# A change to a kernel

A Trainium2 kernel in raw Bass. Each change is traced through the code before it is run; then its result is given, and at the end why.

## The inputs

The reference program's inputs, by name, type and shape:

~~~text
L0_attn_x: float32 [16, 512, 128]
L0_attn_Wq: float32 [128, 128]
L0_attn_bq: float32 [128]
L0_attn_Wk: float32 [128, 128]
L0_attn_bk: float32 [128]
L0_attn_Wv: float32 [128, 128]
L0_attn_bv: float32 [128]
L0_attn_Wo: float32 [128, 128]
L0_attn_bo: float32 [128]
L0_attn_relative_k: float32 [255, 8]
L0_attn_relative_v: float32 [255, 8]
L0_ffn_router_w: float32 [128, 8]
L0_ffn_router_b: float32 [8]
L0_ffn_w1: float32 [8, 128, 256]
L0_ffn_b1: float32 [8, 256]
L0_ffn_w2: float32 [8, 256, 128]
L0_ffn_b2: float32 [8, 128]
L0_ffn_sw1: float32 [2, 128, 256]
L0_ffn_sb1: float32 [2, 256]
L0_ffn_sw2: float32 [2, 256, 128]
L0_ffn_sb2: float32 [2, 128]
~~~

## The kernel

This version passes the check below. Parts that the changes do not touch are left out, as marked.

~~~python
import math
from contextlib import ExitStack
import numpy as np
import concourse.bass as bass
from concourse import mybir
F32 = mybir.dt.float32
F16 = mybir.dt.float16
U32 = mybir.dt.uint32
U8 = mybir.dt.uint8
ALU = mybir.AluOpType
ACT = mybir.ActivationFunctionType
AX_X = mybir.AxisListType.X
P = 128
B, L, D = 16, 512, 128
H, DK = 16, 8
MAX_LEN = 128
NE, NS, HID = 8, 2, 256
EXPERTS = NS + NE
LN_EPS = 1e-5
SCALE = float(np.float32(1.0) / np.sqrt(DK).astype(np.float32))
PAIRS = B // 2
TOK = 2 * L
QT = 4
QUADS = 8
ROWS = QT * QUADS
STEPS = L // ROWS
# ... lines 27 to 29 left out
RK_COLS = 2 * L - QT
RV_COLS = (L - ROWS) + L
# ... lines 32 to 42 left out
FAR_COLS = (RT - FAR) * P
KEYS = L + FAR_COLS
START = 1
W_SCALE = 64.0
# ... lines 47 to 50 left out
IDENT = 36
# ... lines 52 to 55 left out
CHUNKS = 2 * EXPERTS
IN_PAIR = 5
def chunk_in(pair, s, first_step):
    n = pair * IN_PAIR + s - first_step
    return n if first_step <= s < first_step + IN_PAIR and n < CHUNKS else None
OWN = {(0, 1): "values0", (1, 0): "values1"}
FIRST_LOADS = {1: (0, 0), 2: (0, 1), 3: (0, 2), 11: (1, 0), 12: (1, 1), 13: (1, 2)}
# ... lines 63 to 69 left out
def attention_ffn(nc, x, w_qkv, cols, rows, wo_t, bo, rk_win, rv_win, rw, rb, w1, w2, b2,
                  sw1, sw2, sb2, b1_cols, consts, rel_scratch, out):
    with ExitStack() as ctx:
        def sb(name, shape, dt=F32):
            return ctx.enter_context(nc.sbuf_tensor(name, shape, dt))
        def sem(name):
            return ctx.enter_context(nc.semaphore(name))
# ... lines 77 to 81 left out
        m4, iota8, ident = const[:, M4:M4 + 4], const[:, IOTA:IOTA + NE], const[:, IDENT:IDENT + P]
# ... lines 83 to 85 left out
        w_qkv_s = sb("w_qkv_s", [P, 3, D])
        wq_s, wk_s, wv_s = (w_qkv_s[:, i, :] for i in range(3))
        wo_s = sb("wo_s", [P, D])
        cols_s, rows_s = sb("cols_s", [P, 3]), sb("rows_s", [P, 3, D])
# ... lines 90 to 92 left out
        bo_row = sb("bo_row", [P, D])
        rk_split = sb("rk_split", [REL_K, RK_COLS], F16)
        rw_s = sb("rw_s", [P, NE])
        rw_split = sb("rw_split", [P, 2, NE], F16)
        rb_row = sb("rb_row", [P, NE])
        w1_h, w1_l = (sb(n, [P, EXPERTS, HID], F16) for n in ("w1_h", "w1_l"))
        w2_h, w2_l = (sb(n, [P, EXPERTS, 2, D], F16) for n in ("w2_h", "w2_l"))
        b1_s = sb("b1_s", [P, EXPERTS, 2])
        b2_s = sb("b2_s", [EXPERTS, D])
        half_pow = sb("half_pow", [P, 8])
        e_const = sb("e_const", [P, TPB])
        settled, settled_rows = sb("settled", [P, 1]), sb("settled_rows", [P, 4])
        stats = sb("stats", [P, 8, 6])
        mv = sb("mv", [P, 8, 2])
# ... lines 107 to 113 stand in the diff
        keys = [sb(f"keys{i}", [P, 8 * KEYS], F16) for i in range(2)]
        k_both = [a[:, 0:4 * KEYS].rearrange("p (h b c) -> p h b c", h=2, b=2) for a in keys]
        k_hi = [a[:, 4 * KEYS:6 * KEYS].rearrange("p (b c) -> p b c", b=2) for a in keys]
        k_swap = [a[:, 6 * KEYS:8 * KEYS].rearrange("p (b c) -> p b c", b=2) for a in keys]
        v_s = sb("v_s", [P, 8, D])
        v_far = sb("v_far", [P, 2, RT - FAR, D])
# ... lines 120 to 125 stand in the diff
        rv_step = sb("rv_step", [P, RT, ROWS * DK])
        neg_max = sb("neg_max", [P, QUADS])
        row_sum = [sb(f"row_sum{i}", [P, STEPS * QUADS]) for i in range(2)]
        inv_all = sb("inv_all", [P, 2, PAIRS * STEPS * QUADS], F16)
        head_rows, head_scaled = sb("head_rows", [P, 2, H]), sb("head_scaled", [P, 2, H])
        probs = sb("probs", [P, QUADS, L])
        probs_t = [sb(f"probs_t{i}", [P, QUADS, RT, P]) for i in range(2)]
        w1_s = attn_t[:, 3 * TOK:3 * TOK + EXPERTS * HID].rearrange("p (e h) -> p e h", e=EXPERTS)
        w2_s = attn_t[:, 3 * TOK + EXPERTS * HID:3 * TOK + 2 * EXPERTS * HID].rearrange("p (e k d) -> p e k d", e=EXPERTS, k=2)
        rk3 = probs[0:REL_K, 5:7, :].rearrange("p a c -> p (a c)")[:, 0:RK_COLS]
        v_masked = sb("v_masked", [P, 2 * ROWS, 4])
# ... lines 137 to 143 stand in the diff
        x1 = q_f[:, 0:TPB * D].rearrange("p (t d) -> p t d", d=D)
        free = keys[0][:].bitcast(F32)
        acc = free[:, 0:8 * D].rearrange("p (s t d) -> p s t d", s=2, t=TPB)
        h_t = free[:, 8 * D:8 * D + 2 * L].rearrange("p (s c) -> p s c", s=2)
# ... lines 148 to 157 left out
        chosen = sb("chosen", [P, TPB, EXPERTS])
        pick = sb("pick", [P, TPB, 2, NE])
        neg_mean, shift = sb("neg_mean", [P, TPB]), sb("shift", [P, TPB])
        comb = sb("comb", [P, 2, TPB, EXPERTS])
        comb_split = sb("comb_split", [P, TPB, 3, 32], F16)
        comb_t = sb("comb_t", [3 * 32, L], F16)
        b2_split = sb("b2_split", [3 * 32, D], F16)
        split = keys[0][:, 8 * L:12 * L].rearrange("p (a s c) -> p a s c", a=2, s=2)
        h_hi, h_lo = split[:, 0], split[:, 1]
        halves = probs_t[0][:].rearrange("p q r c -> p (q r c)").bitcast(F16).rearrange("p (a s k c) -> p a s k c", a=2, s=SLOTS, k=2)
# ... lines 168 to 174 stand in the diff
        first_q_landed, first_k_landed, rk_high = sem("first_q_landed"), sem("first_k_landed"), sem("rk_high")
        x_batch_landed = sem("x_batch_landed")
        var_ready, rstd_ready, xn_ready, xn_tr = sem("var_ready"), sem("rstd_ready"), sem("xn_ready"), sem("xn_tr")
        xn_t_ready, proj_done, hi_ready = sem("xn_t_ready"), sem("proj_done"), sem("hi_ready")
        q_ready, k_ready, nat_ready = sem("q_ready"), sem("k_ready"), sem("nat_ready")
        nat_tr, q_split_low, v_ready = sem("nat_tr"), sem("q_split_low"), sem("v_ready")
        dve_link, ln_link, inv_link = sem("dve_link"), sem("ln_link"), sem("inv_link")
        k_low_ready, q_low_ready, v_far_ready = sem("k_low_ready"), sem("q_low_ready"), sem("v_far_ready")
        q_split_ready, q_rel_tr = sem("q_split_ready"), sem("q_rel_tr")
        q_rel_ready = sem("q_rel_ready")
        stat_ready, rv_landed = sem("stat_ready"), sem("rv_landed")
        score_done, max_done, exp_done, inv_done = sem("score_done"), sem("max_done"), sem("exp_done"), sem("inv_done")
        tr_done, evac_act, evac_dve = sem("tr_done"), sem("evac_act"), sem("evac_dve")
        av_done, rel_reduced, step_link = sem("av_done"), sem("rel_reduced"), sem("step_link")
        rel_tr, rel_t_ready = sem("rel_tr"), sem("rel_t_ready")
        rel_stored = (sem("rel_stored_even"), sem("rel_stored_odd"))
        rel_landed, rel_nat_tr, o_ready, wo_done = sem("rel_landed"), sem("rel_nat_tr"), sem("o_ready"), sem("wo_done")
        inv_t_done, pool_link = sem("inv_t_done"), sem("pool_link")
        spread_ready = sem("spread_ready")
        ffn_link, x1_var, x1_rstd = sem("ffn_link"), sem("x1_var"), sem("x1_rstd")
        hn_ready, hn_tr, h_ready = sem("hn_ready"), sem("hn_tr"), sem("h_ready")
        h_low, hid_high, hid_low = sem("h_low"), sem("hid_high"), sem("hid_low")
        gate_done, gap_ready, comb_ready = sem("gate_done"), sem("gap_ready"), sem("comb_ready")
        comb_tr, comb_t_ready, bias_done, bias_added = sem("comb_tr"), sem("comb_t_ready"), sem("bias_done"), sem("bias_added")
        up_done, gelu_done, down_done, y_used = sem("up_done"), sem("gelu_done"), sem("down_done"), sem("y_used")
        final_ready, stored = sem("final_ready"), sem("stored")
        LOADS = 5
        W_LOADS = 6
        FFN_LOADS = 7
        SETUP_FIRST, SETUP_DVE = 6, 9
# ... lines 205 to 211 stand in the diff
        counted = (bias_added, h_low, hid_high, inv_link, q_copies_landed, k_copies_landed, x_batch_landed, av_done, bias_done, comb_ready, comb_t_ready, comb_tr,
                   evac_act, evac_dve, exp_done, ffn_link, final_ready, gap_ready, gate_done,
# ... lines 214 to 216 left out
                   stat_ready, step_link, stored, tr_done, up_done, pool_link, spread_ready, inv_t_done,
                   wo_done, x1_rstd, x1_var, y_used)
        counted_back = (down_done, hid_low)
# ... lines 220 to 225 stand in the diff
                sp.dma_start(dst, src).then_inc(loaded, 16)
            def load_w(dst, src):
                sp.dma_start(dst, src).then_inc(w_loaded, 16)
            def load_ffn(dst, src):
                sp.dma_start(dst, src).then_inc(ffn_loaded, 16)
            x_rows = x.rearrange("(n t p) d -> n p t d", t=8, p=P)
            sp.dma_start(x_pair[:], x_rows[0, :, :, :]).then_inc(x_landed, 16)
            load(const[:], consts)
            load(w_qkv_s[:], w_qkv)
            load(cols_s[:], cols)
# ... lines 236 to 241 left out
                sp.sem_inc(semaphore, START)
            for semaphore in counted_back:
                sp.sem_inc(semaphore, SLOTS)
            def load_weights(s):
                if s == 1:
                    load_w(w1_s[:, 0:NS, :], sw1.rearrange("e d h -> d e h"))
                    load_w(w1_s[:, NS:, :], w1.rearrange("e d h -> d e h"))
                if s in (2, 3):
                    k = s - 2
                    load_w(w2_s[:, 0:NS, k, :], sw2[:, k * P:(k + 1) * P, :].rearrange("e h d -> h e d"))
                    load_w(w2_s[:, NS:, k, :], w2[:, k * P:(k + 1) * P, :].rearrange("e h d -> h e d"))
                if s == 4:
                    load_ffn(wo_s[:], wo_t)
                    load_ffn(rw_s[:], rw)
                    for dst, src in ((bo_row, bo), (rb_row, rb)):
                        load_ffn(dst[:], src.partition_broadcast(P))
                    load_ffn(b1_s[:], b1_cols)
                    load_ffn(b2_s[0:NS, :], sb2)
                    load_ffn(b2_s[NS:, :], b2)
            def value_window(pair, s):
                blocks = rv_win[:, ROWS * DK * s:ROWS * DK * s + RT * P * DK].rearrange("p (t c) -> p t c", t=RT)
                sp.wait_ge(av_done, START + pair * STEPS + s)
                sp.dma_start(rv_step[:], blocks[:, :, 0:ROWS * DK]).then_inc(rv_landed, 16)
            def store_rel(pair, row, s):
                sp.wait_ge(rel_t_ready, START + pair * STEPS + s + 1)
                for half in range(2):
                    cols = slice((2 * s + half) * P, (2 * s + half + 1) * P)
                    sp.dma_start(rel_scratch[bass.ds(row, 32), cols], rel_t[32 * half:32 * half + 32, s % 2, :]).then_inc(rel_stored[s % 2], 16)
            def first_queries(cols, landed):
                def part(rows):
                    return rows.rearrange("p (b c) -> p b c", b=2)[:, :, cols]
                sp.wait_ge(hi_ready, START + 2)
                for half in range(2):
# ... lines 275 to 290 stand in the diff
                for half in range(2):
# ... lines 292 to 301 stand in the diff
                    for piece, source in enumerate((k_hi[parity], k_lo)):
                        sp.dma_start(k_both[parity][64 * piece:64 * piece + 64, half, b, :], source[64 * half:64 * half + 64, b, :]).then_inc(k_copies_landed, 16)
                    sp.dma_start(k_swap[parity][64 - 64 * half:128 - 64 * half, b, :], k_hi[parity][64 * half:64 * half + 64, b, :]).then_inc(k_copies_landed, 16)
            def pair_windows(pair, parity, first, ahead):
                row = sp.snap(sp.to_reg(pair * 32))
# ... lines 307 to 310 left out
                for s in range(STEPS):
# ... lines 312 to 315 left out
                    if s >= 3:
                        store_rel(pair, row, s - 3)
# ... lines 318 to 325 left out
                    if not ahead and s in FIRST_LOADS:
                        b, part = FIRST_LOADS[s]
                        if part == 0:
                            if b == 0:
                                sp.wait_ge(q_split_low, START + PAIRS * 2)
# ... lines 331 to 343 left out
            rel_rows = rel_scratch.rearrange("(b h) (t p d) -> b t p h d", h=H, p=P, d=DK)
# ... lines 345 to 358 left out
            def load_next(b):
                sp.wait_ge(rel_nat_tr, START + b)
# ... lines 361 to 371 stand in the diff
                pair_windows(2 * i + 2, 0, False, True)
            pair_windows(PAIRS - 1, 1, False, False)
            value_window(PAIRS - 1, STEPS - 1)
            row_last = sp.snap(sp.to_reg((PAIRS - 1) * 32))
            for s in range(STEPS - 3, STEPS):
                store_rel(PAIRS - 1, row_last, s)
            for half in rel_stored:
                sp.wait_ge(half, START + PAIRS * STEPS * 16)
# ... lines 380 to 387 left out
        def _(pool):
# ... lines 389 to 391 left out
            nc.gpsimd.memset(comb[:], 1.0 / NS / W_SCALE).then_inc(setup_pool, 1)
            nc.gpsimd.memset(chosen[:], 1.0 / NS).then_inc(setup_pool, 1)
# ... lines 394 to 396 left out
            nc.gpsimd.memset(per_scale[:], 1.0 / W_SCALE).then_inc(setup_pool, 1)
            nc.gpsimd.memset(comb_split[:], 0.0).then_inc(setup_pool, 1)
            nc.gpsimd.memset(b2_split[:], 0.0).then_inc(setup_pool, 1)
# ... lines 400 to 403 left out
            def normalised(pair):
                pool.wait_ge(rstd_ready, START + pair + 1)
                for t in range(8):
                    nc.gpsimd.tensor_scalar(x_pair[:, t, :], x_pair[:, t, :], mv[:, t, 0:1], rstd[:, t:t + 1],
                                            ALU.subtract, ALU.mult).then_inc(xn_ready, 1)
            def low_queries(pair, b):
                pool.wait_ge(hi_ready, START + pair * 4 + 2 + b + 1)
                cols = slice(b * L, (b + 1) * L)
                nc.gpsimd.tensor_tensor(q_lo[:, cols], q_f[:, cols], q_hi[:, cols], ALU.subtract).then_inc(q_low_ready, 1)
            def split_low(pair, b):
                pool.wait_ge(q_split_ready, START + pair * 2 + b + 1)
                natural = q_nat[:, b, :].rearrange("p (l h d) -> p h l d", l=QT, d=DK)
                nc.gpsimd.tensor_tensor(q_split[:, b, :, 2, :, :], natural, q_split[:, b, :, 0, :, :], ALU.subtract).then_inc(q_split_low, 1)
            def far_values(pair, b):
                pool.wait_ge(v_ready, START + pair * 2 + b + 1)
                nc.gpsimd.tensor_tensor(v_far[:, b, :, :], v_s[:, b * RT + FAR:b * RT + RT, :],
                                        rv_last_row[:].unsqueeze(1).broadcast_to([P, RT - FAR, D]), ALU.add).then_inc(v_far_ready, 1)
            def spread_high(s):
                rows = q_twice[:].rearrange("p a (b c) -> p (a b) c", b=2)[:, :, s * ROWS:(s + 1) * ROWS]
                nc.gpsimd.tensor_tensor(stat_hi[s % 2][:].rearrange("p a b q (l h) -> p (a b) (q l) h", h=DK),
                                        rows.unsqueeze(3).broadcast_to([P, 4, ROWS, DK]),
                                        mask8h[:].unsqueeze(1).unsqueeze(1).broadcast_to([P, 4, ROWS, DK]), ALU.mult).then_inc(stat_ready, 1)
            def spread_low(s):
                for odd in range(2):
                    rows = q_lo_pair[:, odd, :].rearrange("p (b q o l) -> p b o q l", b=2, o=2, l=QT)[:, :, odd, s * DUOS:(s + 1) * DUOS, :]
                    out = stat_lo[s % 2][:].rearrange("p b (q o) (l h) -> p b o q l h", o=2, h=DK)[:, :, odd, :, :, :]
                    for b in range(2):
                        last = nc.gpsimd.tensor_tensor(out[:, b, :, :, :], rows[:, b, :, :].unsqueeze(3).broadcast_to([P, DUOS, QT, DK]),
                                                       mask8h[:].unsqueeze(1).unsqueeze(1).broadcast_to([P, DUOS, QT, DK]), ALU.mult)
                    last.then_inc(stat_ready, 1)
            def spread_relative(s):
                quads = q_rel[:, s * QUADS:(s + 1) * QUADS, :, :].rearrange("k q g h -> k (q g) h")
                nc.gpsimd.tensor_tensor(
                    stat_rel[s % 2][:].rearrange("k q g l h -> k (q g) l h"),
                    quads.unsqueeze(2).broadcast_to([REL_K, QUADS * 4, QT, DK]),
                    mask4h[0:REL_K].unsqueeze(1).broadcast_to([REL_K, QUADS * 4, QT, DK]), ALU.mult).then_inc(stat_ready, 1)
            def deviations_after(b):
                pool.wait_ge(x1_var, START + b + 1)
                nc.gpsimd.tensor_tensor(var_eps[:, 0:TPB], mv[:, 0:TPB, 1], eps[:], ALU.add).then_inc(pool_link, 1)
                nc.gpsimd.tensor_tensor(neg_mean[:], mv[:, 0:TPB, 0], minus_one[:], ALU.mult).then_inc(pool_link, 1)
# ... lines 444 to 446 left out
                nc.gpsimd.tensor_tensor(shift[:], neg_mean[:], rstd[:, 0:TPB], ALU.mult).then_inc(x1_rstd, 1)
            def gate_exponentials(b):
                pool.wait_ge(gap_ready, START + b * 2 + 2)
                nc.gpsimd.tensor_tensor(e_pair[:, :, 1], e_const[:], gap[:], ALU.pow).then_inc(pool_link, 1)
                pool.wait_ge(pool_link, START + b * POOL_LINKS + 4)
# ... lines 452 to 457 stand in the diff
                else:
                    pool.wait_ge(q_copies_landed, START + (pair + 1) * COPIES * 16)
                for s in range(STEPS):
                    if first and s == GROUP_STEPS:
                        pool.wait_ge(q_copies_landed, START + COPIES * 16)
# ... lines 463 to 472 left out
                            pool.wait_ge(q_rel_ready, START + pair * 4 + 4)
                        spread_relative(s)
# ... lines 475 to 480 stand in the diff
                    if ahead and s == 14:
                        split_low(pair + 1, 0)
# ... lines 483 to 495 left out
            for i in range(PAIRS // 2 - 1):
                pair_steps(2 * i + 1, False, True)
                pair_steps(2 * i + 2, False, True)
            pair_steps(PAIRS - 1, False, False)
            def gate_weights(b, slot):
                pool.wait_ge(pool_link, START + b * POOL_LINKS + 6)
                nc.gpsimd.tensor_tensor(prob2[:], e_pair[:], e_sum[:].unsqueeze(2).broadcast_to([P, TPB, 2]), ALU.mult).then_inc(pool_link, 1)
                pool.wait_ge(pool_link, START + b * POOL_LINKS + 7)
                nc.gpsimd.tensor_tensor(pick[:], pick[:], prob2[:].unsqueeze(3).broadcast_to([P, TPB, 2, NE]), ALU.mult).then_inc(pool_link, 1)
                pool.wait_ge(pool_link, START + b * POOL_LINKS + 8)
                nc.gpsimd.tensor_tensor(chosen[:, :, NS:], pick[:, :, 0, :], pick[:, :, 1, :], ALU.add).then_inc(pool_link, 1)
# ... lines 507 to 509 left out
                nc.gpsimd.tensor_copy(comb_split[:, :, 0:3:2, 0:EXPERTS], chosen[:].unsqueeze(2).broadcast_to([P, TPB, 2, EXPERTS])).then_inc(pool_link, 1)
                pool.wait_ge(pool_link, START + b * POOL_LINKS + 10)
                nc.gpsimd.tensor_tensor(comb_split[:, :, 1, 0:EXPERTS], chosen[:], comb_split[:, :, 0, 0:EXPERTS],
                                        ALU.subtract).then_inc(comb_ready, 1)
# ... lines 514 to 533 left out
        def _(act):
            def rows_t(pair, half, bank):
                act.wait_ge(xn_tr, START + pair * 2 + half + 1)
                nc.scalar.activation(xn_t[:, half * L:(half + 1) * L], ps[:, bank, :], ACT.Copy).then_inc(xn_t_ready, 1)
            def plain_keys(pair, b, bank):
                act.wait_ge(proj_done, START + pair * 6 + b + 1)
                nc.scalar.activation(q_f[:, b * L:(b + 1) * L], ps[:, bank, :], ACT.Copy).then_inc(k_ready, 1)
            def high_keys(pair, parity, b):
                act.wait_ge(k_ready, START + pair * 2 + b + 1)
                plain = q_f[:, b * L:(b + 1) * L]
                nc.scalar.activation(k_hi[parity][:, b, FAR_COLS:KEYS], plain, ACT.Identity, bias=bks_col[:, 0:1])
                nc.scalar.activation(k_hi[parity][:, b, 0:FAR_COLS], plain[:, FAR * P:L], ACT.Identity, bias=bk_far_col[:, 0:1]).then_inc(hi_ready, 1)
            def natural_queries(pair, b, bank):
                act.wait_ge(nat_tr, START + pair * 2 + b + 1)
                nc.scalar.activation(q_nat[:, b, :], ps[:, bank, :], ACT.Copy).then_inc(nat_ready, 1)
            def queries(pair, b, bank):
                act.wait_ge(k_low_ready, START + pair * 2 + b + 1)
                act.wait_ge(proj_done, START + pair * 6 + 2 + b + 1)
                nc.scalar.activation(q_f[:, b * L:(b + 1) * L], ps[:, bank, :], ACT.Identity, bias=bq_col[:, 0:1]).then_inc(q_ready, 1)
            def high_queries(pair, b):
                act.wait_ge(q_ready, START + pair * 2 + b + 1)
                nc.scalar.activation(q_hi[:, b * L:(b + 1) * L], q_f[:, b * L:(b + 1) * L], ACT.Copy).then_inc(hi_ready, 1)
            def first_high_queries(b):
                act.wait_ge(q_ready, START + b + 1)
                nc.scalar.activation(q_hi[:, b * L:(b + 1) * L], q_f[:, b * L:(b + 1) * L], ACT.Copy).then_inc(hi_ready, 1)
            def first_high_keys(b, bank):
                act.wait_ge(proj_done, START + 2 + b + 1)
                nc.scalar.activation(k_hi[0][:, b, FAR_COLS:KEYS], ps[:, bank, :], ACT.Identity, bias=bks_col[:, 0:1]).then_inc(k_ready, 1)
                nc.scalar.activation(k_hi[0][:, b, 0:FAR_COLS], ps[:, bank, FAR * P:L], ACT.Identity, bias=bk_far_col[:, 0:1]).then_inc(hi_ready, 1)
# ... lines 563 to 569 stand in the diff
                act.wait_ge(q_rel_tr, START + pair * 4 + b * 2 + half + 1)
                nc.scalar.activation(q_rel[:, :, b * 2 + half, :], bank_h(bank, 8 * P)[0:REL_K, :].rearrange("k (h q) -> k q h", h=DK),
                                     ACT.Copy).then_inc(q_rel_ready, 1)
            def evacuate(pair, s, j):
                for q in (IN_ROUND * j + 2, IN_ROUND * j + 3):
                    act.wait_ge(tr_done, START + pair * TILES + s * QUADS + q + 1)
                    nc.scalar.activation(probs_t[s % 2][:, q, :, :].rearrange("p r c -> p (r c)"), ps[:, tr_bank(q), :], ACT.Copy).then_inc(evac_act, 1)
# ... lines 577 to 584 left out
            def normalised(b, slot):
                act.wait_ge(x1_rstd, START + b + 1)
                for t in range(TPB):
                    last = nc.scalar.activation(x1[:, t, :], acc[:, slot, t, :], ACT.Identity, bias=shift[:, t:t + 1], scale=rstd[:, t:t + 1])
                last.then_inc(hn_ready, 1)
            def first_h(bank):
                act.wait_ge(hn_tr, START + 1)
                nc.scalar.activation(h_t[:, 0, :], ps[:, bank, :], ACT.Copy).then_inc(h_ready, 1)
                nc.scalar.activation(h_hi[:, 0, :], ps[:, bank, :], ACT.Copy).then_inc(h_ready, 1)
            def score_round(pair, parity, s, j, first, ahead):
# ... lines 595 to 612 left out
                if j == 1:
                    evacuate(pair, s, 0)
                elif s:
# ... lines 616 to 622 stand in the diff
                    high_keys(pair + 1, 1 - parity, j)
                if ahead and j == 1 and s in (12, 13):
                    high_queries(pair + 1, s - 12)
# ... lines 626 to 634 left out
            def prepare_h(b, slot):
                act.wait_ge(hn_tr, START + b + 1)
                nc.scalar.activation(h_t[:, slot, :], ps[:, 0, :], ACT.Copy).then_inc(h_ready, 1)
                nc.scalar.activation(h_hi[:, slot, :], ps[:, 0, :], ACT.Copy).then_inc(h_ready, 1)
            def hidden(b, slot, e):
                n = slot * EXPERTS + e
                act.wait_ge(hid_low, SLOTS + b * EXPERTS + e - SLOTS + 1)
                for k in range(2):
                    act.wait_ge(up_done, START + b * 20 + e * 2 + k + 1)
                    nc.scalar.activation(hid[:, n % SLOTS, k, :], ps[:, up_bank(e, k), :], ACT.Gelu, bias=b1_s[:, e, k:k + 1],
                                         scale=1.0 / W_SCALE).then_inc(gelu_done, 1)
                act.wait_ge(down_done, SLOTS + b * EXPERTS + e - SLOTS + 1)
                act.wait_ge(gelu_done, START + b * 20 + e * 2 + 2)
                nc.scalar.activation(hid_h[:, n % SLOTS, :, :], hid[:, n % SLOTS, :, :], ACT.Copy).then_inc(hid_high, 1)
            def batch(b, slot, ahead):
                for e in range(EXPERTS):
# ... lines 651 to 657 left out
            def prepare_weights(b):
                act.wait_ge(comb_tr, START + b + 1)
                nc.scalar.activation(comb_t[:], bank_h(0, L)[0:3 * 32, :], ACT.Copy).then_inc(comb_t_ready, 1)
            act.wait_ge(loaded, 16 * LOADS)
            nc.scalar.activation(rk_split[:], rk3, ACT.Copy).then_inc(rk_high, 1)
# ... lines 663 to 665 left out
            for b in range(2):
                first_high_queries(b)
# ... lines 668 to 673 stand in the diff
            pair_steps(0, 0, True, True)
            for i in range(PAIRS // 2 - 1):
                pair_steps(2 * i + 1, 1, False, True)
                pair_steps(2 * i + 2, 0, False, True)
            pair_steps(PAIRS - 1, 1, False, False)
            last_step(PAIRS - 1)
            act.wait_ge(ffn_loaded, 16 * FFN_LOADS)
# ... lines 681 to 686 left out
        def _(dve):
# ... lines 688 to 712 left out
            def low_keys(pair, parity, b):
                dve.wait_ge(hi_ready, START + pair * 4 + b + 1)
                plain = q_f[:, b * L:(b + 1) * L]
                nc.vector.scalar_tensor_tensor(k_lo[:, b, FAR_COLS:KEYS], plain, bks_col[:, 0:1], k_hi[parity][:, b, FAR_COLS:KEYS], ALU.add, ALU.subtract)
                nc.vector.scalar_tensor_tensor(k_lo[:, b, 0:FAR_COLS], plain[:, FAR * P:L], bk_far_col[:, 0:1], k_hi[parity][:, b, 0:FAR_COLS],
                                               ALU.add, ALU.subtract).then_inc(k_low_ready, 1)
            def first_normalised():
                dve.wait_ge(rstd_ready, START + 1)
                for t in range(8):
                    nc.vector.tensor_scalar(x_pair[:, t, :], x_pair[:, t, :], mv[:, t, 0:1], rstd[:, t:t + 1],
                                            ALU.subtract, ALU.mult).then_inc(xn_ready, 1)
# ... lines 724 to 726 left out
            def first_low_queries(b):
                dve.wait_ge(hi_ready, START + b + 1)
                cols = slice(b * L, (b + 1) * L)
                nc.vector.tensor_tensor(q_lo[:, cols], q_f[:, cols], q_hi[:, cols], ALU.subtract).then_inc(q_low_ready, 1)
            def first_low_keys(b, bank):
                dve.wait_ge(hi_ready, START + 2 + b + 1)
# ... lines 733 to 745 stand in the diff
                nc.vector.tensor_copy(q_split[:, b, :, 0, :, :], natural).then_inc(dve_link, 1)
                dve.wait_ge(dve_link, START + pair * 2 + b + 1)
                nc.vector.tensor_copy(q_split[:, b, :, 1, :, :], q_split[:, b, :, 0, :, :]).then_inc(q_split_ready, 1)
            def first_relative_queries(b, bank):
                dve.wait_ge(q_rel_tr, START + b * 2 + 2)
                nc.vector.tensor_copy(q_rel[:, :, b * 2 + 1, :],
                                      bank_h(bank, 8 * P)[0:REL_K, :].rearrange("k (h q) -> k q h", h=DK)).then_inc(q_rel_ready, 1)
            def values(pair, b, bank):
                dve.wait_ge(proj_done, START + pair * 6 + 5 + b)
                nc.vector.tensor_tensor(v_s[:, b * 4:b * 4 + 4, :], ps[:, bank, :].rearrange("p (t c) -> p t c", t=RT),
                                        bv_row[:].unsqueeze(1).broadcast_to([P, RT, D]), ALU.add).then_inc(v_ready, 1)
# ... lines 757 to 765 left out
            def mask_products(pair, s):
                dve.wait_ge(av_done, START + pair * STEPS + s + 1)
                nc.vector.tensor_tensor(v_masked[:], ps[:, AV_BANK, 0:256].rearrange("p (c h) -> p c h", h=4),
                                        m4.unsqueeze(1).broadcast_to([P, 2 * ROWS, 4]), ALU.mult).then_inc(step_link, 1)
                nc.vector.tensor_tensor(r_masked[:], ps[:, AV_BANK, 256:512].rearrange("p (g l h) -> p g l h", l=QT, h=DK),
                                        m4.unsqueeze(1).unsqueeze(3).broadcast_to([P, 8, QT, DK]), ALU.mult).then_inc(step_link, 1)
# ... lines 772 to 785 left out
            def score_round(pair, parity, s, j, first, ahead):
# ... lines 787 to 818 left out
                else:
                    if products:
                        rel_out(*trailing)
                    evacuate(pair, s, 0)
# ... lines 823 to 834 stand in the diff
                        first_statistics()
                    if (s, j) == (9, 1):
# ... lines 837 to 862 left out
            def choice_picks(b, link):
                link.wait()
                link(nc.vector.tensor_copy(top_f[:], top_i[:, :, 0:2]))
                nc.vector.tensor_tensor(gap[:], top8[:, :, 1], top8[:, :, 0], ALU.subtract).then_inc(gap_ready, 1)
# ... lines 867 to 875 left out
            def first_division(bank):
                dve.wait_ge(ffn_link, START + 1)
                dve.wait_ge(inv_t_done, START + 1)
                nc.vector.tensor_tensor(by_query(o_sum_t), ps[:, bank, :].rearrange("p (l c) -> p l c", l=QT), by_query(o_sum_t), ALU.mult).then_inc(o_ready, 1)
# ... lines 880 to 883 left out
            def first_rows():
                dve.wait_ge(ffn_link, START + 2)
                nc.vector.tensor_tensor(acc[:, 0, :, :], x1, bo_row[:].unsqueeze(1).broadcast_to([P, TPB, D]), ALU.add).then_inc(ffn_link, 1)
# ... lines 887 to 897 left out
            def first_low():
                dve.wait_ge(h_ready, START + 2)
                nc.vector.tensor_tensor(h_lo[:, 0, :], h_t[:, 0, :], h_hi[:, 0, :], ALU.subtract).then_inc(h_low, 1)
            def first_gates(bank):
                dve.wait_ge(gate_done, START + 1)
                sums = ps[:, bank, 0:TPB * 2 * NE].rearrange("p (t a e) -> p t a e", t=TPB, a=2)
                nc.vector.scalar_tensor_tensor(gates[:], sums[:, :, 0, :], 1.0 / W_SCALE, rb_row[:].unsqueeze(1).broadcast_to([P, TPB, NE]),
                                               ALU.mult, ALU.add).then_inc(ffn_link, 1)
# ... lines 906 to 916 stand in the diff
                high, low = (inv_all[:, a, bass.ds(pair * STEPS * QUADS, STEPS * QUADS)] for a in range(2))
                dve.wait_ge(inv_link, START + pair * 2 + 1)
                nc.vector.tensor_scalar(high, row_sum[parity][:], INV_SCALE, None, ALU.mult).then_inc(inv_link, 1)
                dve.wait_ge(inv_link, START + pair * 2 + 2)
                nc.vector.scalar_tensor_tensor(low, row_sum[parity][:], INV_SCALE, high, ALU.mult, ALU.subtract).then_inc(inv_done, 1)
# ... lines 922 to 939 left out
            def prepare_attention(b, link):
# ... lines 941 to 944 left out
                nc.vector.tensor_tensor(by_query(o_sum_t), ps[:, 1, :].rearrange("p (l c) -> p l c", l=QT), by_query(o_sum_t), ALU.mult).then_inc(o_ready, 1)
# ... lines 946 to 1016 left out
            def setup():
                nc.vector.tensor_reduce(head_rows[:].rearrange("p b (a h) -> p (b a) h", a=2),
                                        ident.rearrange("p (c l h) -> p c h l", l=QT, h=DK), op=ALU.add, axis=AX_X).then_inc(setup_dve, 1)
                dve.wait_ge(setup_dve, SETUP_FIRST + 1)
                nc.vector.tensor_scalar(head_scaled[:], head_rows[:], 1.0 / INV_SCALE, None, ALU.mult).then_inc(setup_dve, 1)
                dve.wait_ge(rk_high, 1)
                nc.vector.tensor_tensor(rk_split[32:64, :], rk3[32:64, :], rk_split[32:64, :], ALU.subtract).then_inc(setup_dve, 1)
# ... lines 1024 to 1043 left out
            pair_steps(0, 0, True, True)
            for i in range(PAIRS // 2 - 1):
                pair_steps(2 * i + 1, 1, False, True)
# ... lines 1047 to 1057 stand in the diff
                batch(2 * i, 0, True)
                batch(2 * i + 1, 1, True)
            batch(B - 2, 0, True)
            batch(B - 1, 1, False)
        @block.tensor
        def _(pe):
            pe.wait_ge(loaded, 16 * LOADS)
# ... lines 1065 to 1153 left out
            def first_terms(parity, s, q):
                group = s // GROUP_STEPS
                for b in range(2):
                    for half in range(2):
                        at = b * 64 + half * 32
# ... lines 1159 to 1167 left out
            def low_terms(parity, s, p):
                group = s // GROUP_STEPS
                for q, source in ((2 * p, k_hi[parity]), (2 * p + 1, k_swap[parity])):
                    for b in range(2):
                        for half in range(2):
                            at, row = b * 64 + half * 32, 64 * (half ^ (q % 2))
# ... lines 1174 to 1214 left out
            def value_products(pair, s, b):
# ... lines 1216 to 1224 left out
                for rt, (block, far) in enumerate(group_blocks(group)):
                    for g in range(4):
                        at = b * 64 + (g // 2) * 32
                        cols = probs_t[s % 2][:, :, rt, at:at + 32].rearrange("p q (l h) -> p q l h", l=QT)[:, :, :, (g % 2) * 4:(g % 2) * 4 + 4]
# ... lines 1229 to 1245 left out
            def score_round(pair, parity, s, j, first, ahead):
# ... lines 1247 to 1273 left out
                if piece == "spread":
                    pe.wait_ge(spread_ready, START + 2)
                    spread_reciprocals(0, 0, 0, PIECE_BANK)
                if piece == "output":
                    pe.wait_ge(ffn_loaded, 16 * FFN_LOADS)
                    prepare_output(0, PIECE_BANK)
# ... lines 1280 to 1285 stand in the diff
                    if s >= 2:
                        rel_transposes(pair, s - 2)
# ... lines 1288 to 1297 left out
            def last_step(pair):
                s = STEPS - 1
# ... lines 1300 to 1306 stand in the diff
                rel_transposes(pair, s - 1)
                up(0, 0, 1)
# ... lines 1309 to 1322 left out
            def spread_reciprocals(b, parity, pair, bank):
                for l in range(QT):
                    for low in range(2):
                        last = nc.tensor.matmul(ps[:, bank, l * P:(l + 1) * P], spread_rows[parity][:, l, :, :].rearrange("p h d -> p (h d)"),
                                                inv_all[:, low, bass.ds(pair * STEPS * QUADS, STEPS * QUADS)], start=low == 0, stop=low == 1)
# ... lines 1328 to 1342 left out
            def prepare_gates(b, slot, bank):
# ... lines 1344 to 1346 left out
                for t in range(TPB):
                    cols = slice(t * P, (t + 1) * P)
# ... lines 1349 to 1366 left out
            def up(b, slot, e):
                if e == 0:
                    pe.wait_ge(h_low, START + b + 1)
                for k in range(2):
                    if b is not first_batch or e >= 2:
                        pe.wait_ge(gelu_done, START + b * 20 + e * 2 + k - 3)
                    cols = slice(k * P, (k + 1) * P)
# ... lines 1374 to 1443 left out
def relative_windows(table_k, table_v):
    n = 2 * MAX_LEN - 1
    def at(apart):
        index = apart + MAX_LEN - 1
        return np.clip(np.where(index < 0, index + n, index), 0, n - 1)
    rows, cols = np.arange(QT)[:, None], np.arange(RK_COLS)[None, :]
    keys = table_k[at(cols - (L - QT) - rows)]
    rk = np.ascontiguousarray(keys.transpose(0, 2, 1).reshape(QT * DK, RK_COLS))
    part, cols = np.arange(P)[:, None], np.arange(RV_COLS)[None, :]
    rv = np.ascontiguousarray(table_v[at(part - cols + (L - P))].reshape(P, RV_COLS * DK))
    return rk, rv
def constants():
    row = np.arange(P)[:, None]
# ... lines 1457 to 1491 left out
~~~

## The check

Each version is built for the chip and then run in the instruction-level simulator with its race detector on. The run must end, and the outputs must be finite and agree with the reference within bounds. A version can fail by a data race, a semaphore race, a deadlock, NaN or inf, wrong values, a read of memory that it has not written, or a refusal by the build. The simulator fills memory that was never written with NaN and refuses most reads of bytes that still belong to an earlier tile.

## Change 1, to the kernel above

~~~diff
--- before.py
+++ after.py
@@ -107,7 +107,7 @@
         var_eps = sb("var_eps", [P, 8])
         rstd = sb("rstd", [P, 8])
         xn_t = sb("xn_t", [P, TOK])
-        q_hi, q_lo = (sb(n, [P, TOK], F16) for n in ("q_hi", "q_lo"))
+        q_hi = sb("q_hi", [P, TOK], F16)
         k_lo = sb("k_lo", [P, 2, KEYS], F16)
         q_twice = sb("q_twice", [P, 2, TOK], F16)
         q_f = sb("q_f", [P, TOK])
@@ -120,6 +120,7 @@
         q_split = sb("q_split", [P, 2, H, 3, QT, DK], F16)
         q_rel = sb("q_rel", [REL_K, P, 4, DK], F16)
         q_lo_pair = sb("q_lo_pair", [P, 2, TOK], F16)
+        q_lo = q_lo_pair[:, 0, :]
         stat_hi = [sb(f"stat_hi{i}", [P, 2, 2, QUADS, ROWS], F16) for i in range(2)]
         stat_lo = [sb(f"stat_lo{i}", [P, 2, QUADS, ROWS], F16) for i in range(2)]
         stat_rel = [sb(f"stat_rel{i}", [REL_K, QUADS, 4, QT, DK], F16) for i in range(2)]
@@ -137,7 +138,8 @@
         r_masked = sb("r_masked", [P, 8, QT, DK])
         rel_o = sb("rel_o", [P, 4, 32])
         rel_t = sb("rel_t", [64, 2, P])
-        spread_rows = [a[:, 0:QT * D].rearrange("p (l h d) -> p l h d", l=QT, h=H) for a in (q_hi, q_lo)]
+        spread_other = sb("spread_other", [P, QT * D], F16)
+        spread_rows = [a[:, 0:QT * D].rearrange("p (l h d) -> p l h d", l=QT, h=H) for a in (q_hi, spread_other)]
         rel_nat = x_pair[:, TPB:2 * TPB, :].rearrange("p t (h d) -> p t h d", h=H)
         q_nat = x_pair[:].rearrange("p (b t) d -> p b (t d)", b=2)
         o_sum_t = xn_t[:, 0:L]
@@ -168,7 +170,7 @@
         hid_h, hid_l = halves[:, 0], halves[:, 1]
         hid = probs[:].rearrange("p (e k) c -> p e k c", e=SLOTS)
         loaded, w_loaded, ffn_loaded = sem("loaded"), sem("w_loaded"), sem("ffn_loaded")
-        w_high, w_low = sem("w_high"), sem("w_low")
+        w_high, w_low, ffn_setup = sem("w_high"), sem("w_low"), sem("ffn_setup")
         setup_dve = sem("setup_dve")
         setup_pool = sem("setup_pool")
         x_landed, q_copies_landed, k_copies_landed = sem("x_landed"), sem("q_copies_landed"), sem("k_copies_landed")
@@ -205,7 +207,7 @@
         SETUP_POOL = 11
         POOL_LINKS = 10
         STAT_OPS = 4
-        COPIES = 8
+        COPIES = 6
         KEY_COPIES = 12
         counted_first = (ln_link, var_ready, rstd_ready, xn_ready, xn_tr, xn_t_ready, proj_done, q_ready, hi_ready, nat_tr, nat_ready, dve_link, k_ready, q_low_ready, k_low_ready,
                    q_split_ready, q_split_low, q_rel_tr, q_rel_ready)
@@ -220,6 +222,12 @@
         block = ctx.enter_context(nc.Block())
         def bank_h(bank, n):
             return ps[:, bank, :].bitcast(F16)[:, 0:n]
+        def first_keys(queue, b, cols, landed):
+            queue.wait_ge(k_low_ready, START + b + 1)
+            for half in range(2):
+                for piece, source in enumerate((k_hi[0], k_lo)):
+                    queue.dma_start(k_both[0][64 * piece:64 * piece + 64, half, b, cols], source[64 * half:64 * half + 64, b, cols]).then_inc(landed, 16)
+                queue.dma_start(k_swap[0][64 - 64 * half:128 - 64 * half, b, cols], k_hi[0][64 * half:64 * half + 64, b, cols]).then_inc(landed, 16)
         @block.sync
         def _(sp):
             def load(dst, src):
@@ -275,16 +283,8 @@
                     for copy in range(2):
                         sp.dma_start(part(q_twice[64 * copy:64 * copy + 64, half, :]), part(q_hi[64 * half:64 * half + 64, :])).then_inc(landed, 16)
                 sp.wait_ge(q_low_ready, START + 2)
-                for odd in range(2):
-                    for half in range(2):
-                        at = 64 * (half ^ odd)
-                        sp.dma_start(part(q_lo_pair[at:at + 64, odd, :]), part(q_lo[64 * half:64 * half + 64, :])).then_inc(landed, 16)
-            def first_keys(b, cols, landed):
-                sp.wait_ge(k_low_ready, START + b + 1)
                 for half in range(2):
-                    for piece, source in enumerate((k_hi[0], k_lo)):
-                        sp.dma_start(k_both[0][64 * piece:64 * piece + 64, half, b, cols], source[64 * half:64 * half + 64, b, cols]).then_inc(landed, 16)
-                    sp.dma_start(k_swap[0][64 - 64 * half:128 - 64 * half, b, cols], k_hi[0][64 * half:64 * half + 64, b, cols]).then_inc(landed, 16)
+                    sp.dma_start(part(q_lo_pair[64 - 64 * half:128 - 64 * half, 1, :]), part(q_lo[64 * half:64 * half + 64, :])).then_inc(landed, 16)
             def copy_queries(pair):
                 sp.wait_ge(stat_ready, START + pair * STEPS * STAT_OPS)
                 sp.wait_ge(hi_ready, START + pair * 4 + 4)
@@ -292,10 +292,8 @@
                     for copy in range(2):
                         sp.dma_start(q_twice[64 * copy:64 * copy + 64, half, :], q_hi[64 * half:64 * half + 64, :]).then_inc(q_copies_landed, 16)
                 sp.wait_ge(q_low_ready, START + pair * 2 + 2)
-                for odd in range(2):
-                    for half in range(2):
-                        at = 64 * (half ^ odd)
-                        sp.dma_start(q_lo_pair[at:at + 64, odd, :], q_lo[64 * half:64 * half + 64, :]).then_inc(q_copies_landed, 16)
+                for half in range(2):
+                    sp.dma_start(q_lo_pair[64 - 64 * half:128 - 64 * half, 1, :], q_lo[64 * half:64 * half + 64, :]).then_inc(q_copies_landed, 16)
             def copy_keys(pair, parity, b):
                 sp.wait_ge(k_low_ready, START + pair * 2 + b + 1)
                 for half in range(2):
@@ -361,11 +359,10 @@
                 sp.wait_ge(x1_var, START + b)
                 load_rel(b)
             first_queries(slice(0, P), first_q_landed)
-            for b in range(2):
-                first_keys(b, slice(0, L), first_k_landed)
+            first_keys(sp, 1, slice(0, L), first_k_landed)
             first_queries(slice(P, L), q_copies_landed)
             for b in range(2):
-                first_keys(b, slice(L, KEYS), k_copies_landed)
+                first_keys(sp, b, slice(L, KEYS), k_copies_landed)
             pair_windows(0, 0, True, True)
             for i in range(PAIRS // 2 - 1):
                 pair_windows(2 * i + 1, 1, False, True)
@@ -452,6 +449,16 @@
                 nc.gpsimd.tensor_tensor(e_sum[:], e_pair[:, :, 0], e_pair[:, :, 1], ALU.add).then_inc(pool_link, 1)
                 pool.wait_ge(pool_link, START + b * POOL_LINKS + 5)
                 nc.gpsimd.tensor_tensor(e_sum[:], e_sum[:], minus_one[:], ALU.pow).then_inc(pool_link, 1)
+            def low_weights(n):
+                pool.wait_ge(w_high, n + 1)
+                if n < EXPERTS:
+                    high, low, weights = w1_h[:, n, :], w1_l[:, n, :], w1_s[:, n, :]
+                else:
+                    high, low, weights = w2_h[:, n - EXPERTS, :, :], w2_l[:, n - EXPERTS, :, :], w2_s[:, n - EXPERTS, :, :]
+                nc.gpsimd.tensor_tensor(low, weights, high, ALU.subtract).then_inc(w_low, 1)
+            def spread_heads(b):
+                nc.gpsimd.tensor_tensor(spread_rows[b], head_scaled[:, b, :].unsqueeze(1).unsqueeze(3).broadcast_to([P, QT, H, DK]),
+                                        m4.unsqueeze(2).unsqueeze(3).broadcast_to([P, QT, H, DK]), ALU.mult).then_inc(spread_ready, 1)
             def pair_steps(pair, first, ahead):
                 if first:
                     pool.wait_ge(first_q_landed, COPIES * 16)
@@ -475,6 +482,11 @@
                     if s == 2:
                         for b in range(2):
                             far_values(pair, b)
+                    chunk = chunk_in(pair, s, 3)
+                    if chunk is not None:
+                        low_weights(chunk)
+                    if not ahead and s in (3, 4):
+                        spread_heads(s - 3)
                     if ahead and s == 8:
                         deviations(pair + 1)
                         normalised(pair + 1)
@@ -563,7 +575,8 @@
             def high_weights(n):
                 act.wait_ge(w_loaded, 32 if n < EXPERTS else 16 * W_LOADS)
                 high, weights = (w1_h[:, n, :], w1_s[:, n, :]) if n < EXPERTS else (w2_h[:, n - EXPERTS, :, :], w2_s[:, n - EXPERTS, :, :])
-                nc.scalar.activation(high, weights, ACT.Copy, scale=W_SCALE).then_inc(w_high, 1)
+                nc.scalar.activation(high, weights, ACT.Copy, scale=W_SCALE)
+                nc.scalar.activation(weights, weights, ACT.Copy, scale=W_SCALE).then_inc(w_high, 1)
             def relative_queries(pair, b, half, bank, first):
                 if not first:
                     act.wait_ge(stat_ready, START + (pair * STEPS - 1) * STAT_OPS + 1)
@@ -616,7 +629,7 @@
                     evacuate(pair, s - 1, 1)
                 elif not first:
                     evacuate(pair - 1, STEPS - 1, 1)
-                chunk = chunk_in(pair, s, 3)
+                chunk = chunk_in(pair, s, 2)
                 if j == 0 and chunk is not None:
                     high_weights(chunk)
                 if ahead and s == 10:
@@ -668,6 +681,7 @@
             for b in range(2):
                 natural_queries(0, b, 6 + b)
                 first_high_keys(b, 2 + b)
+            first_keys(act, 0, slice(0, L), first_k_landed)
             for b in range(2):
                 relative_queries(0, b, 0, 2 * b, True)
             act.wait_ge(setup_dve, SETUP_DVE)
@@ -733,13 +747,6 @@
                 nc.vector.scalar_tensor_tensor(k_lo[:, b, FAR_COLS:KEYS], ps[:, bank, :], bks_col[:, 0:1], k_hi[0][:, b, FAR_COLS:KEYS], ALU.add, ALU.subtract)
                 nc.vector.scalar_tensor_tensor(k_lo[:, b, 0:FAR_COLS], ps[:, bank, FAR * P:L], bk_far_col[:, 0:1], k_hi[0][:, b, 0:FAR_COLS],
                                                ALU.add, ALU.subtract).then_inc(k_low_ready, 1)
-            def low_weights(n):
-                dve.wait_ge(w_high, n + 1)
-                if n < EXPERTS:
-                    high, low, weights = w1_h[:, n, :], w1_l[:, n, :], w1_s[:, n, :]
-                else:
-                    high, low, weights = w2_h[:, n - EXPERTS, :, :], w2_l[:, n - EXPERTS, :, :], w2_s[:, n - EXPERTS, :, :]
-                nc.vector.scalar_tensor_tensor(low, weights, W_SCALE, high, ALU.mult, ALU.subtract).then_inc(w_low, 1)
             def split_queries(pair, b):
                 dve.wait_ge(nat_ready, START + pair * 2 + b + 1)
                 natural = q_nat[:, b, :].rearrange("p (l h d) -> p h l d", l=QT, d=DK)
@@ -823,12 +830,7 @@
                     evacuate(pair, s, 1)
                 if (s, j) == (0, 1) and not first:
                     reciprocals(pair - 1, 1 - parity)
-                chunk = chunk_in(pair, s, 7)
-                if j == 1 and chunk is not None:
-                    low_weights(chunk)
                 if not ahead:
-                    if (s, j) == (3, 1):
-                        spread_heads()
                     if (s, j) == (8, 1):
                         first_rows()
                     if (s, j) == (9, 0):
@@ -906,11 +908,6 @@
                 dve.wait_ge(ffn_link, START + 5)
                 nc.vector.scalar_tensor_tensor(gates[:], sums[:, :, 1, :], 1.0 / W_SCALE, gates[:], ALU.mult, ALU.add).then_inc(ffn_link, 1)
             first_links = Links(ffn_link, 6)
-            def spread_heads():
-                dve.wait_ge(q_copies_landed, START + PAIRS * COPIES * 16)
-                for b in range(2):
-                    nc.vector.tensor_tensor(spread_rows[b], head_scaled[:, b, :].unsqueeze(1).unsqueeze(3).broadcast_to([P, QT, H, DK]),
-                                            m4.unsqueeze(2).unsqueeze(3).broadcast_to([P, QT, H, DK]), ALU.mult).then_inc(spread_ready, 1)
             def reciprocals(pair, parity):
                 dve.wait_ge(exp_done, START + (pair + 1) * TILES)
                 nc.vector.reciprocal(row_sum[parity][:], row_sum[parity][:]).then_inc(inv_link, 1)
@@ -1047,11 +1044,11 @@
                 pair_steps(2 * i + 2, 0, False, True)
             dve.wait_ge(ffn_loaded, 16 * FFN_LOADS)
             for row in (0, 1):
-                nc.vector.tensor_scalar(b2_split[32 * row:32 * row + EXPERTS, :], b2_s[:], W_SCALE, None, ALU.mult).then_inc(w_low, 1)
-            nc.vector.tensor_scalar(rw_split[:, 0, :], rw_s[:], W_SCALE, None, ALU.mult).then_inc(w_low, 1)
-            dve.wait_ge(w_low, CHUNKS + 3)
-            nc.vector.scalar_tensor_tensor(b2_split[64:64 + EXPERTS, :], b2_s[:], W_SCALE, b2_split[0:EXPERTS, :], ALU.mult, ALU.subtract).then_inc(w_low, 1)
-            nc.vector.scalar_tensor_tensor(rw_split[:, 1, :], rw_s[:], W_SCALE, rw_split[:, 0, :], ALU.mult, ALU.subtract).then_inc(w_low, 1)
+                nc.vector.tensor_scalar(b2_split[32 * row:32 * row + EXPERTS, :], b2_s[:], W_SCALE, None, ALU.mult).then_inc(ffn_setup, 1)
+            nc.vector.tensor_scalar(rw_split[:, 0, :], rw_s[:], W_SCALE, None, ALU.mult).then_inc(ffn_setup, 1)
+            dve.wait_ge(ffn_setup, 3)
+            nc.vector.scalar_tensor_tensor(b2_split[64:64 + EXPERTS, :], b2_s[:], W_SCALE, b2_split[0:EXPERTS, :], ALU.mult, ALU.subtract).then_inc(ffn_setup, 1)
+            nc.vector.scalar_tensor_tensor(rw_split[:, 1, :], rw_s[:], W_SCALE, rw_split[:, 0, :], ALU.mult, ALU.subtract).then_inc(ffn_setup, 1)
             pair_steps(PAIRS - 1, 1, False, False)
             last_step(PAIRS - 1, 1)
             for i in range(B // 2 - 1):
@@ -1280,6 +1277,7 @@
                 if piece == "hidden":
                     prepare_h(0, PIECE_BANK)
                 if piece == "gates":
+                    pe.wait_ge(ffn_setup, 5)
                     prepare_gates(0, 0, PIECE_BANK)
                 here = (pair, s, j, first, ahead)
                 if j == 1:
@@ -1300,7 +1298,8 @@
                 value_products(pair, s - 1, 1)
                 relative_products(pair, s - 1, 1)
                 transposes(pair, s, 1, False)
-                pe.wait_ge(w_low, CHUNKS + 5)
+                pe.wait_ge(w_low, CHUNKS)
+                pe.wait_ge(ffn_setup, 5)
                 up(0, 0, 0)
                 value_products(pair, s, 0)
                 relative_products(pair, s, 0)
~~~

### Trace

1. The hunks, in order.
- q_lo loses its own buffer (P x TOK F16).
- q_lo becomes the view q_lo_pair[:, 0, :].
- spread_other (P x 512 F16) replaces q_lo as the second spread_rows buffer.
- Semaphore ffn_setup is added; COPIES goes from 8 to 6.
- first_keys moves to block scope and takes a queue.
- first_queries and copy_queries drop the odd=0 copies.
- SP issues the first key copies for b=1 only.
- Pool gains low_weights (chunk_in first_step 3) and spread_heads at s 3 and 4 of the last pair.
- ACT high_weights gains an in-place scaling and starts at s=2; ACT issues the b=0 first key copies.
- DVE loses low_weights and spread_heads; the b2/rw splits count on ffn_setup.
- PE waits for ffn_setup 5 before the gates, and for w_low CHUNKS plus ffn_setup 5 in last_step.

2. Space. The removed q_lo frees 1024*2 = 2048 bytes per partition; spread_other takes 512*2 = 1024. The total falls.

3. Is dropping odd=0 equivalent? The old target was `at = 64 * (half ^ odd)`. With odd=0, half 0 went to 0..63 and half 1 to 64..127, an identity copy of q_lo into q_lo_pair[:, 0]. The view now holds those values directly. With odd=1, half 0 went to 64 and half 1 to 0. The new slice 64-64*half : 128-64*half gives 64..127 and 0..63, the same. Source and destination are different rows of the middle dim, so they do not overlap.

4. Copy counts. q_twice takes 2*2 = 4 copies and the low part 2, so 6 = COPIES. The first pair puts 96 on first_q_landed and 96 on q_copies_landed. Later pairs add 96 each, and Pool waits START + (pair+1)*96. These agree.

5. Who writes q_lo_pair[:, 0] before spread_low reads it? For pair 0, DVE does, in first_low_queries with q_low_ready. SP waits `q_low_ready, START + 2` before the two low copies, and Pool waits `first_q_landed, COPIES * 16`, so the write is ordered before the read. For later pairs Pool itself writes in low_queries. The Trainium skill (GPSIMD engine reference) warns that consecutive Pool instructions are no barrier between cores, but SP waits on q_low_ready, and Pool then waits for the full q_copies_landed before its first spread. That closes the read after write.

6. Does low_queries(pair+1) overwrite row 0 while spread_low(pair, s) still needs it? q_lo was separate before, so an early call was harmless; now it must follow spread_low(15), which reads both b's columns of row 0. The printed loop places `spread_relative(s)` ahead of the optional work, and split_low(pair+1, 0) sits at s == 14. The call to low_queries is in the lines left out. ACT makes high queries at s 12 and 13 of its own loop, which neither forces nor forbids an early call. A call at s=15 or after the loop is clean, since each core reads its own partitions before writing them. A call at s=14 or earlier would give wrong low parts for quads of step 15. The printed lines do not show it, so no fault is established here, but the risk remains open.

7. The write to row 0 against the DMAs of the current pair that read it: after the first pair, Pool passed `q_copies_landed, START + (pair + 1) * COPIES * 16` before its spreads, and in pair 0 it passes first_q_landed before them and q_copies_landed at `s == GROUP_STEPS`, so those reads have ended by then. The write to row 1 by copy_queries waits for `stat_ready, START + pair * STEPS * STAT_OPS`. The four increments per step are high 1, low 2 and relative 1, so all earlier reads are over.

8. First key copies on ACT. ACT and SP are both HWDGE issuers. ACT waits `k_low_ready, START + 1`. DVE gives it after waiting hi_ready START+3, which is the second activation of first_high_keys(0), so k_hi[0] and k_lo for b=0 are complete. ACT issued both first_high_keys before this wait, so DVE has its input. Could DVE be held by something ACT does later? relative_queries comes later on ACT, and DVE's first_relative_queries(0) waits for q_rel_tr START+2, which PE produces; the two halves of b=0 are evacuated separately. Keys occupy banks 2 and 3, and ACT's relative banks are 0 and 2, so bank 2 can be reused only after the key reads. No printed line makes DVE need ACT's relative_queries before first_low_keys(0).

9. first_k_landed now counts from two queues. Six copies per b make 12 = KEY_COPIES, 192 in all. The waiter is left out. DMA completions even from one issuer have no FIFO order (the DMA page of the Trainium skill), so a partial wait would have been ambiguous already; a full one is met only by all twelve. The slices for b=0 and b=1 are disjoint.

10. Weight arithmetic. ACT writes high = fp16(64w), then weights = 64w in place. The multiplication by 64 is exact, so Pool's `ALU.subtract` gives 64w - high, as the old instruction did. The first activation reads weights and the second overwrites them in place, later on the ScalarE queue. w_high sits on the second, so n+1 implies both are done. Pool's operands are SBUF, fp32 and fp16, as in low_queries.

11. Chunk trips. ACT: pair 0, s=2 gives n=0, s=6 gives 4; pair 1, s=2 gives 5; pair 3, s=6 gives 19. Pool: pair 0, s=3 gives 0, s=7 gives 4; pair 3, s=7 gives 19. Pool at s=3 waits for w_high 1 after it has spread step 3, so ACT's step 2 has its stationaries and no cycle forms.

12. Does ACT at s=2 starve the weight loads? It waits w_loaded 32, from load_weights(1). SP's window wait before load_weights(1) is for av_done >= START + 0, which START alone meets. ACT also runs `evacuate(pair, s - 1, 1)` before high_weights, so PE has that step's data from ACT. No cycle.

13. w1_s and w2_s alias attn_t from 3*TOK. w1_s covers 3072..5631 and w2_s 5632..8191. If attention pair p writes columns p*TOK on, pair 3 touches w1_s, whose chunks end in pair 1. Pair 5 first touches w2_s, whose chunks end in pair 3. Pool's later stat_ready increments feed PE's later scores, so its reads are ordered before those writes.

14. spread_heads on Pool. spread_rows[0] is q_hi[:, 0:512]. Pool's top-of-pair wait for pair 7 equals the removed `START + PAIRS * COPIES * 16`, so the DMA reads of q_hi have ended. head_scaled is counted in setup_dve, and ACT waits SETUP_DVE before its steps, whose later results gate PE and Pool. The broadcasts give [P, 4, 16, 8] = 512 elements. PE waits spread_ready START+2, met by the two Pool increments. spread_other has no other printed user.

15. ffn_setup: two b2 increments and one rw make 3, met by `dve.wait_ge(ffn_setup, 3)`; two more make 5. All precede DVE's last pair, in which PE first waits. w_low gets exactly 20 from Pool and PE waits CHUNKS = 20. A left-out waiter above 20 would hang; none is printed.

16. Weighing. Every printed producer, count and wait closes. The riskiest new access is low_queries(pair+1) writing q_lo_pair[:, 0]. Its DMA readers are closed by Pool's q_copies_landed wait; its place against spread_low(15) rests on a line left out, and a fault there would show as wrong values. Nothing printed shows that fault, so the forecast is a pass with that reservation.

Verdict before the run: it passes the check (chance of passing: 69 in 100).

### Result

The version failed with a semaphore race.

~~~text
SemaphoreRace: Activation (I-4718) waits for semaphore $101 w_loaded >= 32, which can be met by SP (I-180) (incremented it to 16), SP (I-181) (incremented it to 32) and also by SP (I-184) (incremented it to 48), SP (I-185) (incremented it to 64): on hardware the wait may pass after either.
~~~

## Trying a fix

Activation waits for w_loaded >= 32, meant as the two w1_s loads, SP I-180 and I-181. I-184 and I-185, the two w2_s loads of load_weights(2), raise the same semaphore to 48 and 64. Each load may contribute increments from several engines before an earlier load is complete, so 32 need not mean that w1_s has landed. The line `chunk = chunk_in(pair, s, 2)` moved the first wait from step 3 to step 2 and set the report off; why step 3 passed likely rests on left-out lines. A repair can give the w1_s pair a count of its own. A separate semaphore keeps the early step and adds no stall to SP; w_loaded then counts four w2_s loads, awaited only in full. The other printed load waits, on loaded and ffn_loaded, use totals.

~~~diff
--- before.py
+++ after.py
@@ -171,4 +171,5 @@
         hid = probs[:].rearrange("p (e k) c -> p e k c", e=SLOTS)
         loaded, w_loaded, ffn_loaded = sem("loaded"), sem("w_loaded"), sem("ffn_loaded")
+        w1_loaded = sem("w1_loaded")
         w_high, w_low, ffn_setup = sem("w_high"), sem("w_low"), sem("ffn_setup")
         setup_dve = sem("setup_dve")
@@ -202,5 +203,5 @@
         final_ready, stored = sem("final_ready"), sem("stored")
         LOADS = 5
-        W_LOADS = 6
+        W_LOADS = 4
         FFN_LOADS = 7
         SETUP_FIRST, SETUP_DVE = 6, 9
@@ -253,6 +254,6 @@
             def load_weights(s):
                 if s == 1:
-                    load_w(w1_s[:, 0:NS, :], sw1.rearrange("e d h -> d e h"))
-                    load_w(w1_s[:, NS:, :], w1.rearrange("e d h -> d e h"))
+                    sp.dma_start(w1_s[:, 0:NS, :], sw1.rearrange("e d h -> d e h")).then_inc(w1_loaded, 16)
+                    sp.dma_start(w1_s[:, NS:, :], w1.rearrange("e d h -> d e h")).then_inc(w1_loaded, 16)
                 if s in (2, 3):
                     k = s - 2
@@ -574,5 +575,8 @@
                 nc.scalar.activation(k_hi[0][:, b, 0:FAR_COLS], ps[:, bank, FAR * P:L], ACT.Identity, bias=bk_far_col[:, 0:1]).then_inc(hi_ready, 1)
             def high_weights(n):
-                act.wait_ge(w_loaded, 32 if n < EXPERTS else 16 * W_LOADS)
+                if n < EXPERTS:
+                    act.wait_ge(w1_loaded, 32)
+                else:
+                    act.wait_ge(w_loaded, 16 * W_LOADS)
                 high, weights = (w1_h[:, n, :], w1_s[:, n, :]) if n < EXPERTS else (w2_h[:, n - EXPERTS, :, :], w2_s[:, n - EXPERTS, :, :])
                 nc.scalar.activation(high, weights, ACT.Copy, scale=W_SCALE)
~~~

w1_loaded receives exactly 32 and w_loaded exactly 64, so neither wait can be met by a load it did not mean. One more semaphore is used and no memory. A left-out wait for w_loaded with a literal 96 would hang; one written with W_LOADS follows the new total. The place of low_queries(pair + 1) against the last spread_low, and the left-out waiter on first_k_landed, remain unseen and could hide a second fault. A pass is more likely than not. Chance of passing: 77 in 100.

The patched version failed with a data race.

~~~text
RaceCondition: Single-core race (core 0)
WRITE(q_lo_pair) without proper synchronization with prior op READ(q_lo_pair) which is Pool instruction #121, but this WRITE is only synchronized with Pool instructions through #119.
Prior Instruction I-2911 :  PL TensorTensor out=[dt.float16@stat_lo0_set:[[512, 128], [64, 4], [1, 32]]] in=[dt.float16@q_lo_pair_set+448:[[2048, 128], [8, 4], [1, 4], [0, 8]], dt.float16@mask8h_set:[[8, 128], [0, 4], [0, 4], [1, 8]]] op=AluOpType.mult 
Current Instruction I-2926 :  PL TensorTensor wait:S[hi_ready]>=8 out=[dt.float16@q_lo_pair_set:[[2048, 128], [1, 512]]] in=[dt.float32@q_f_set:[[1024, 128], [1, 512]], dt.float16@q_hi_set:[[1024, 128], [1, 512]]] op=AluOpType.subtract  update:S[q_low_ready]++1
~~~

### A second try, on top of the first

The semaphore race is gone and a data race that it hid now shows; the first cause held. I-2926 waits for hi_ready >= 8, which is 1 + 4 + 2 + 0 + 1: low_queries(1, 0), writing columns 0 to 511 of row 0. I-2911 reads from offset 448 = 14 * 32, so it belongs to spread_low(14) of pair 0. It is Pool instruction 121, while the write is synchronised only through 119. Step 6 named this overlap but excused Pool's own order. The line `q_lo = q_lo_pair[:, 0, :]` made the early write meet the readers; likely step 15 follows too. A wait inside low_queries could then deadlock. A row per pair parity needs none: pair + 1 writes the row whose readers ended before Pool's q_copies_landed wait. spread_other goes, as pair 6's row is free in pair 7.

~~~diff
--- before.py
+++ after.py
@@ -120,5 +120,5 @@
         q_split = sb("q_split", [P, 2, H, 3, QT, DK], F16)
         q_rel = sb("q_rel", [REL_K, P, 4, DK], F16)
-        q_lo_pair = sb("q_lo_pair", [P, 2, TOK], F16)
+        q_lo_pair = sb("q_lo_pair", [P, 3, TOK], F16)
         q_lo = q_lo_pair[:, 0, :]
         stat_hi = [sb(f"stat_hi{i}", [P, 2, 2, QUADS, ROWS], F16) for i in range(2)]
@@ -139,6 +139,5 @@
         rel_o = sb("rel_o", [P, 4, 32])
         rel_t = sb("rel_t", [64, 2, P])
-        spread_other = sb("spread_other", [P, QT * D], F16)
-        spread_rows = [a[:, 0:QT * D].rearrange("p (l h d) -> p l h d", l=QT, h=H) for a in (q_hi, spread_other)]
+        spread_rows = [a[:, 0:QT * D].rearrange("p (l h d) -> p l h d", l=QT, h=H) for a in (q_hi, q_lo)]
         rel_nat = x_pair[:, TPB:2 * TPB, :].rearrange("p t (h d) -> p t h d", h=H)
         q_nat = x_pair[:].rearrange("p (b t) d -> p b (t d)", b=2)
@@ -295,5 +294,5 @@
                 sp.wait_ge(q_low_ready, START + pair * 2 + 2)
                 for half in range(2):
-                    sp.dma_start(q_lo_pair[64 - 64 * half:128 - 64 * half, 1, :], q_lo[64 * half:64 * half + 64, :]).then_inc(q_copies_landed, 16)
+                    sp.dma_start(q_lo_pair[64 - 64 * half:128 - 64 * half, 1, :], q_lo_pair[64 * half:64 * half + 64, 2 * (pair % 2), :]).then_inc(q_copies_landed, 16)
             def copy_keys(pair, parity, b):
                 sp.wait_ge(k_low_ready, START + pair * 2 + b + 1)
@@ -408,5 +407,5 @@
                 pool.wait_ge(hi_ready, START + pair * 4 + 2 + b + 1)
                 cols = slice(b * L, (b + 1) * L)
-                nc.gpsimd.tensor_tensor(q_lo[:, cols], q_f[:, cols], q_hi[:, cols], ALU.subtract).then_inc(q_low_ready, 1)
+                nc.gpsimd.tensor_tensor(q_lo_pair[:, 2 * (pair % 2), cols], q_f[:, cols], q_hi[:, cols], ALU.subtract).then_inc(q_low_ready, 1)
             def split_low(pair, b):
                 pool.wait_ge(q_split_ready, START + pair * 2 + b + 1)
@@ -422,7 +421,8 @@
                                         rows.unsqueeze(3).broadcast_to([P, 4, ROWS, DK]),
                                         mask8h[:].unsqueeze(1).unsqueeze(1).broadcast_to([P, 4, ROWS, DK]), ALU.mult).then_inc(stat_ready, 1)
+            low_row = [0]
             def spread_low(s):
                 for odd in range(2):
-                    rows = q_lo_pair[:, odd, :].rearrange("p (b q o l) -> p b o q l", b=2, o=2, l=QT)[:, :, odd, s * DUOS:(s + 1) * DUOS, :]
+                    rows = q_lo_pair[:, 1 if odd else low_row[0], :].rearrange("p (b q o l) -> p b o q l", b=2, o=2, l=QT)[:, :, odd, s * DUOS:(s + 1) * DUOS, :]
                     out = stat_lo[s % 2][:].rearrange("p b (q o) (l h) -> p b o q l h", o=2, h=DK)[:, :, odd, :, :, :]
                     for b in range(2):
@@ -462,4 +462,5 @@
                                         m4.unsqueeze(2).unsqueeze(3).broadcast_to([P, QT, H, DK]), ALU.mult).then_inc(spread_ready, 1)
             def pair_steps(pair, first, ahead):
+                low_row[0] = 2 * (pair % 2)
                 if first:
                     pool.wait_ge(first_q_landed, COPIES * 16)
~~~

Even pairs use row 0 and odd pairs row 2, while row 1 keeps the swapped copy, so low_queries(pair + 1) no longer meets a spread of the current pair. COPIES stays 6. Three rows and no spread_other give the 6144 bytes per partition that q_lo and q_lo_pair took before change 1. A left-out use of q_lo for odd pairs would read the wrong row, and a fault elsewhere in the moved Pool work may still be hidden. Chance of passing: 77 in 100.

The patched version passed the check.

The run confirms that separate counts and a low row per pair parity pass together; the patched version was not run on a chip. Both overlaps are cured, with no order added. Given up: the failing version's smaller buffers, as 6144 bytes per partition replace 5120. COPIES stays 6. The second try's "likely step 15 follows too" was a guess at left-out lines and remains untested: the call to `low_queries` is not printed, and the message names only a read of step 14.

## Why change 1 failed

A wait for at least a count is safe from an uncounted increment when that increment is ordered after the wait or after the increments it counted; here the loads of load_weights(2) were neither. The Trainium skill's DMA page agrees that in-flight DMAs sharing a semaphore can fill each other's count. A chip would be harmed: ACT could read `w1_s` before it lands, then rescale it in place. In the passing kernel the wait of 32 also stands, one step later, and no printed line protects it; why the check let it pass there cannot be told from the printed lines.

The second fault has its own rule: once an early result shares a buffer with the current pair's operand, its write must come after every read of that operand. On Pool the check did not take program order for this: the message counts the write as synchronised only through Pool instruction 119. Before the change `q_lo` had its own buffer, and the copy into row 0 of `q_lo_pair` waited for all of the pair's `stat_ready` increments. If the write precedes the last spread, the chip gets wrong low parts. Behind all spreads, each core would read its own partitions first.

The trace in hindsight. Step 12 asked only whether the loads could be starved. It took a threshold equal to the first two loads as one that only they can meet, although `if s in (2, 3):` sends four more to the same semaphore, for a total of 96. Step 9 had the needed test in hand when it called a partial wait on DMA completions ambiguous, but applied it to `first_k_landed` alone.

Step 6 came close to the second fault and left it as an open risk. It asked only where the call stands relative to step 15. For the check it also had to ask which wait orders Pool's write behind Pool's reads; no printed one does. Step 16 said that a fault there would show as wrong values; it showed as a data race. The patched version gives each pair parity its own low row, so the place of the call no longer matters. Step 16's "Every printed producer, count and wait closes" overlooked the partial `w_loaded` wait.

To carry over. When a change moves a wait on a DMA semaphore earlier, compare its threshold with the total of all loads that can be in flight on that semaphore by then. A threshold below that total can be made safe by an ordering that holds the later loads back, or by its own semaphore. When a change merges two buffers, find what orders each early write behind the last read of the old contents, or keep one copy per generation. Program order has to place the write behind that read, and between two Pool instructions this check may ask for a wait as well.
